# A change to a kernel

A Trainium2 kernel in raw Bass. Each change is traced through the code before it is run; then its result is given, and at the end why.

## The inputs

From the reference program:

~~~python
kernel_name = 'mk_prb_d1_jaxref_r8_51bd08'
~~~

The reference program's inputs, by name, type and shape:

~~~text
L0_attn_x: float32 [16, 256, 128]
L0_attn_W_q: float32 [128, 128]
L0_attn_W_k: float32 [128, 128]
L0_attn_W_v: float32 [128, 128]
L0_attn_W_o: float32 [128, 128]
L0_attn_gn_weight: float32 [128]
L0_attn_gn_bias: float32 [128]
L0_ffn_norm_w: float32 [128]
L0_ffn_w_macro: float32 [4, 128]
L0_ffn_w_micro: float32 [4, 2, 128]
L0_ffn_w1: float32 [8, 256, 128]
L0_ffn_w2: float32 [8, 128, 256]
~~~

## The kernel

This version passes the check below. Parts that the changes do not touch are left out, as marked.

~~~python
from contextlib import ExitStack
import concourse.bass as bass
from concourse import mybir
F32 = mybir.dt.float32
F32R = mybir.dt.float32r
ALU = mybir.AluOpType
ACT = mybir.ActivationFunctionType
AX_X = mybir.AxisListType.X
P = 128
B, T, D = 16, 256, 128
H = 16
DH = D // H
GH = 4
G = H // GH
TB = T // P
ITEM = 512
TI = ITEM // P
NI = B * T // ITEM
SLOTS = 2 * NI
E = 8
NG, PG = 4, 2
F = 256
FC = F // P
K = E * FC
LAG = 3
RING = 4
NR = NG + E
# ... lines 28 to 35 stand in the diff
                  ("qdecay", GH * T), ("kdecay", T), ("kdecay_tok", P), ("qdecay_plain", P),
                  ("headmask", P), ("causal", P), ("headmean", P)):
    CONST[_name] = (_at, _at + _w)
# ... lines 39 to 46 stand in the diff
GN_OPS = 10
def constants():
    import numpy as np
    c = np.zeros((P, NCONST), np.float32)
    def put(name, a):
        lo, hi = CONST[name]
        c[:, lo:hi] = np.asarray(a, np.float64).reshape(a.shape[0], -1)
# ... lines 54 to 56 left out
    t = np.arange(T)[None, :]
# ... lines 58 to 62 left out
    put("kdecay_tok", (g ** -np.arange(P)[None, :]).T)
# ... lines 64 to 67 left out
    put("qdecay_plain", q[:, P:T])
    put("earlier", np.tile((np.arange(NG)[:, None] > np.arange(NG)[None, :]).astype(float)[None], (P, 1, 1)))
    put("wins_needed", np.tile(np.arange(NG)[None] - 1.0, (P, 1)))
    put("minus_half", np.full((P, 8), -0.5))
# ... lines 72 to 77 stand in the diff
    eng.wait_ge(sem, value)
def program(nc, x, w_q, w_k, w_v, w_o, gn_weight, gn_bias, norm_w, w_macro, w_micro, w1, w2, const, out):
    z_dram = nc.dram_tensor("z_rounds", (2 * NI * ITEM, D), F32, kind="Internal").ap()
    xa_dram = nc.dram_tensor("x_plus_attn", (B * T, D), F32, kind="Internal").ap()
    c_dram = nc.dram_tensor("combine", (SLOTS * E * TI, P), F32, kind="Internal").ap()
    x_rows = x.rearrange("b t d -> (b t) d")
    out_rows = out.rearrange("b t d -> (b t) d")
    def item_rows(rows, i):
        return rows[bass.ds(i * ITEM, ITEM), :].rearrange("(t p) d -> p t d", p=P)
    def batch_rows(rows, b):
        return rows[bass.ds(b * T, T), :].rearrange("(t p) d -> p t d", p=P)
    with ExitStack() as ctx:
        def sb(name, shape, dt=F32):
            return ctx.enter_context(nc.sbuf_tensor(name, shape, dt))
        def bank(name):
            return ctx.enter_context(nc.psum_tensor(name, [P, 512], F32))
        def sem(name):
            return ctx.enter_context(nc.semaphore(name))
        cst = sb("cst", [P, NCONST])
        def const_of(name):
            return cst[:, CONST[name][0]:CONST[name][1]]
        ident = const_of("ident")
        vecs = sb("vecs", [P, 3])
# ... lines 101 to 106 stand in the diff
        w1hi = sb("w1hi", [P, K, P], F32R)
# ... lines 108 to 121 stand in the diff
        rstd = sb("rstd", [P, TI])
        zhi = sb("zhi", [P, 2, ITEM], F32R)
        zlo = sb("zlo", [P, 2, ITEM], F32R)
        lgT = sb("lgT", [P, ITEM])
        logit = sb("logit", [P, TI, NR])
        rt = sb("rt", [P, 24, TI * NG])
        beats = sb("beats", [P, 3, TI, NG, NG])
        combine = sb("combine_tok", [P, NG, PG, TI])
        combine_T = sb("combine_T", [E * TI, P])
        cbc = sb("cbc", [P, 2, E, ITEM])
        hf = sb("hf", [P, RING, ITEM])
# ... lines 133 to 139 left out
        xt = sb("xt", [P, TB, D])
# ... lines 141 to 155 left out
        ynT = sb("ynT", [P, T])
        xa_out = sb("xa_out", [P, TB, D])
        up = [bank(f"up{n}") for n in range(2)]
        down = [bank(f"down{n}") for n in range(2)]
        m0, m1, pp, yy = bank("m0"), bank("m1"), bank("pp"), bank("yy")
        wbank = up + down
# ... lines 162 to 172 stand in the diff
        s_base = sem("s_base")
# ... lines 174 to 179 stand in the diff
        s_whi = sem("s_whi")
        s_wlo = sem("s_wlo")
        s_ln = sem("s_ln")
        s_ln_step = sem("s_ln_step")
        s_ln_var = sem("s_ln_var")
        s_ln_pow = sem("s_ln_pow")
# ... lines 186 to 225 left out
        s_gn_ms = sem("s_gn_ms")
        s_gn_pow = sem("s_gn_pow")
        s_yn = sem("s_yn")
# ... lines 229 to 237 stand in the diff
                slot(it * 2 + 1, 1, second=True)
                slot(it * 2 + 2, 0, second=True)
            for i in range(SLOTS - 1 - 2 * pairs_alone, SLOTS - 1):
                slot(i, i % 2, second=True)
            slot(SLOTS - 1, 1, second=True, last=True)
# ... lines 243 to 278 stand in the diff
                    sp.wait_ge(s_xa_stored, (i - NI) * 32 + 32)
                    sp.dma_start(xa_in[:], item_rows(xa_dram, i - NI)).then_inc(s_xa_in, 16)
            def finish_store(i, second):
                if second:
                    sp.wait_ge(s_fin_out, at(i - NI, 1, 1))
                else:
                    sp.wait_ge(s_fin_sum, at(i, 1, 1))
                dst = item_rows(out_rows, i - NI) if second else item_rows(z_dram, i + NI)
                sp.dma_start(dst, res[:]).then_inc(s_z_stored, 16)
# ... lines 288 to 294 stand in the diff
                    sp.wait_ge(s_xT, at(i, 1, 1))
                    if first:
                        sp.wait_ge(s_z_stored, 16)
                    sp.dma_start(xt[:], batch_rows(z_dram, i + 1)).then_inc(s_xt, 16)
# ... lines 299 to 318 stand in the diff
        def _(pe):
            pe.wait_ge(s_const0, 16)
            def weights(n):
# ... lines 322 to 340 stand in the diff
                pe.wait_ge(s_zn, at(j, 1, 1))
                wait(pe, s_cT_sb, at(j, 1, 0))
                for t in range(TI):
                    mm = pe.transpose(pp[:, t * P:(t + 1) * P], zn[:, t, :], ident)
                mm.then_inc(s_zT, 1)
            def prep_logits(j, par):
                pe.wait_ge(s_zlo, at(j, 1, 1))
                pe.matmul(pp[:, :], rhi[:], zhi[:, par, :], start=True, stop=False)
                pe.matmul(pp[:, :], rlo[:], zhi[:, par, :], start=False, stop=False)
                pe.matmul(pp[:, :], rhi[:], zlo[:, par, :], start=False, stop=True).then_inc(s_lgT, 1)
            def prep_logits_back(j):
                pe.wait_ge(s_lgT_sb, at(j, 1, 1))
                for t in range(TI):
                    mm = pe.transpose(pp[:, t * P:(t + 1) * P], lgT[:, t * P:(t + 1) * P], ident)
                mm.then_inc(s_logit, 1)
            def prep_combine(j):
                pe.wait_ge(s_router, at(j, ROUTER_OPS, ROUTER_OPS))
                pe.transpose(pp[0:E * TI, 0:P], combine[:].rearrange("p g k t -> p (g k t)"), ident)\
                    .then_inc(s_cT, 1)
            def expert_up(i, par, k):
                if k == 0:
                    pe.wait_ge(s_zlo, at(i, 1, 1))
                wait(pe, s_hhi, at(i, K, k - 1))
# ... lines 364 to 366 left out
                pe.matmul(o, w1hi[:, k, :], zlo[:, par, :], start=False, stop=True).then_inc(s_up, 1)
            def expert_down(i, k):
                e, first = k // FC, k % FC == 0
                pe.wait_ge(s_hlo, at(i, K, k + 1))
                if first:
                    wait(pe, s_prod, at(i, E, e - 1))
# ... lines 373 to 375 left out
                pe.matmul(o, w2hi[:, k, :], hlo[:, k % RING, :], start=False, stop=not first)\
                    .then_inc(s_down, 1)
            def finish(i, par):
                pe.wait_ge(s_acc, at(i, E - 1, E - 1))
                pe.wait_ge(s_logit_sb, min(i + 3, SLOTS) if isinstance(i, int) else at(i, 1, 3))
                for t in range(TI):
                    mm = pe.transpose(pp[:, t * P:(t + 1) * P], acc[:, par, t * P:(t + 1) * P], ident)
                mm.then_inc(s_fin, 1)
            def ret_transpose(i):
                if isinstance(i, int) and i == 0:
                    pe.wait_ge(s_ln, 1)
# ... lines 387 to 393 stand in the diff
            def ret_qk(i):
                pe.wait_ge(s_xT_sb, at(i, 1, 1))
                pe.matmul(m1[:, 0:T], wT[:, 0, :], xT[:], start=True, stop=True)
                pe.matmul(m1[:, T:2 * T], wT[:, 1, :], xT[:], start=True, stop=True).then_inc(s_qk, 1)
            def ret_vk(i):
                for t in range(TB):
                    mm = pe.matmul(m0[:, t * T:(t + 1) * T], xT[:, t * P:(t + 1) * P],
                                   wT[:, 1:3, :].rearrange("p a n -> p (a n)"), start=True, stop=True)
                mm.then_inc(s_vk, 1)
# ... lines 403 to 407 left out
            def ret_score(i, t, g):
# ... lines 409 to 414 left out
                rows = slice(32 * g, 32 * g + 32)
                pe.matmul(o[:, :], kT[rows, t * P:(t + 1) * P], qblk[rows, :, t * P:(t + 1) * P],
                          start=True, stop=True, tile_position=(32 * g, 0)).then_inc(s_score, 1)
            def ret_av(i, t):
                pe.wait_ge(s_A, at(i, TB * G, (t + 1) * G))
                o = yy[:, t * P:(t + 1) * P]
                if t == 0:
                    wait(pe, s_wo_sb, at(i, 1, 0))
                else:
                    pe.matmul(o, state[:], q1[:], start=True, stop=False, skip_group_check=True)
                for h in range(GH):
                    for g in range(G):
                        mm = pe.matmul(yy[32 * g:32 * g + 32, t * P:(t + 1) * P],
# ... lines 428 to 430 left out
                mm.then_inc(s_av, 1)
            def ret_head_mean(i):
                pe.wait_ge(s_gn, at(i, GN_OPS, 6))
                pe.matmul(yy[:, T:T + 2], const_of("headmean"), ghm[:], start=True, stop=True)\
                    .then_inc(s_gn_ps, 1)
            def ret_out(i):
                pe.wait_ge(s_yn, at(i, 1, 1))
                for t in range(TB):
# ... lines 439 to 460 stand in the diff
                        expert_down(i, k - LAG)
                    elif not first:
                        expert_down(i - 1, k - LAG + K)
                    if k == 0:
                        ret_transpose(i)
                    if k == 1:
                        ret_qk(i)
                    if k == 2:
                        ret_vk(i)
                    if k == 1 and not first:
                        ret_head_mean(i - 1)
                    if k == 4:
# ... lines 473 to 478 stand in the diff
                        if k == 5:
                            prep_logits(i + 1, 1 - par)
                        if k == 6:
                            prep_logits_back(i + 1)
                    if k == 9 and not first:
                        finish(i - 1, 1 - par)
                    if 5 <= k < 5 + TB * G:
                        ret_score(i, (k - 5) // G, (k - 5) % G)
                    if k == 10:
                        ret_av(i, 0)
                    if k == 14:
                        ret_av(i, 1)
                    if k == 13 and not last:
                        if not first:
                            pe.wait_ge(s_fin_sum, at(i, 1, 0))
                        prep_combine(i + 1)
            slots_of(pe, slot)
            for k in range(K - LAG, K):
                expert_down(SLOTS - 1, k)
            ret_head_mean(B - 1)
            ret_out(B - 1)
# ... lines 500 to 523 stand in the diff
                act.wait_ge(s_zT, at(j, 1, 1))
                wait(act, s_up, at(j, K, -K))
                act.activation(zhi[:, par, :], pp[:, :], ACT.Copy, scale=norm_col).then_inc(s_zhi, 1)
# ... lines 527 to 529 left out
            def router_tanh(j):
                act.wait_ge(s_router, at(j, ROUTER_OPS, 5))
                act.activation(rt[:, 6, :], rt[:, 5, :], ACT.Tanh, scale=0.5).then_inc(s_tanh, 1)
                act.activation(rt[:, 7, :], rt[:, 3, :], ACT.Abs).then_inc(s_tanh, 1)
                act.wait_ge(s_tanh, at(j, 3, 2))
                act.activation(rt[:, 8, :], rt[:, 7, :], ACT.Tanh, scale=0.5).then_inc(s_tanh, 1)
            def prep_combine(j):
                act.wait_ge(s_cT, at(j, 1, 1))
                wait(act, s_c_stored, at(j, 16, 0))
                act.activation(combine_T[:], pp[0:E * TI, 0:P], ACT.Copy).then_inc(s_cT_sb, 1)
            def hidden(i, k):
                act.wait_ge(s_up, at(i, K, k + 1))
                wait(act, s_hlo, at(i, K, k + 1 - RING))
                act.activation(hf[:, k % RING, :], up[k % 2][:, :], ACT.Silu).then_inc(s_hf, 1)
                wait(act, s_down, at(i, K, k + 1 - RING))
                act.activation(hhi[:, k % RING, :], up[k % 2][:, :], ACT.Silu).then_inc(s_hhi, 1)
            def ret_xT(i):
                act.wait_ge(s_xT, at(i, 1, 1))
                wait(act, s_vk, at(i, 1, 0))
                act.activation(xT[:], m0[:, 0:T], ACT.Copy).then_inc(s_xT_sb, 1)
            def ret_v(i):
                act.wait_ge(s_vk, at(i, 1, 1))
                wait(act, s_av, at(i, TB, 0))
                for t in range(TB):
                    src = m0[:, t * T + P:(t + 1) * T].rearrange("p (g h d) -> p g h d", g=G, h=GH)
                    flat = vpad[:, t].rearrange("p g h a d -> p g (h a) d")[:, :, ::GH + 1, :]
                    act.activation(flat, src, ACT.Copy).then_inc(s_v_sb, 1)
                act.activation(v0[:], m0[:, P:T], ACT.Copy).then_inc(s_v_sb, 1)
            def ret_norm(i):
                act.wait_ge(s_gn, at(i, GN_OPS, GN_OPS))
# ... lines 560 to 580 stand in the diff
                        ret_xT(i)
                    if k == 2:
# ... lines 583 to 588 stand in the diff
                        if k == 5:
                            prep_logits(i + 1)
                        if k == 8:
                            router_tanh(i + 1)
                        if k == 13:
                            prep_combine(i + 1)
            slots_of(act, slot)
# ... lines 596 to 635 stand in the diff
            dve.memset(rlo[:].bitcast(F32), 0.0).then_inc(s_zero, 1)
            dve.memset(vpad[:].rearrange("p t g h a d -> p (t g h a d)"), 0.0).then_inc(s_zero, 1)
            def prep_mean_square(j):
# ... lines 639 to 641 left out
                dve.tensor_scalar(ms[:, 1, :], ms[:, 0, :], 1.0 / D, RMS_EPS, ALU.mult, ALU.add)\
                    .then_inc(s_ms, 1)
            def prep_low(j, par):
                dve.wait_ge(s_zhi, at(j, 1, 1))
                dve.scalar_tensor_tensor(out=zlo[:, par, :], in0=pp[:, :], scalar=norm_col,
# ... lines 647 to 658 left out
            def router(j, part):
                m = logit[:, :, 0:NG]
                u = logit[:, :, NG:NR].rearrange("p t (g k) -> p t g k", k=PG)
                def need(n):
                    dve.wait_ge(s_router, at(j, ROUTER_OPS, n))
                if part == 0:
# ... lines 665 to 674 left out
                    dve.tensor_tensor(row(5), m, wide(one(0)), ALU.subtract).then_inc(s_router, 1)
# ... lines 676 to 678 left out
                    dve.tensor_tensor(beats[:, 1], beats[:, 0], early, ALU.mult).then_inc(s_router, 1)
                if part == 1:
                    need(6)
                    dve.tensor_tensor(beats[:, 2], beats[:, 1], beats[:, 1].rearrange("p t i j -> p t j i"),
                                      ALU.subtract).then_inc(s_router, 1)
# ... lines 684 to 704 left out
                if part == 3:
                    need(14)
                    dve.tensor_tensor(row(16), row(15), row(10), ALU.mult).then_inc(s_router, 1)
# ... lines 708 to 710 left out
                    dve.tensor_tensor(row(21), row(16), row(12), ALU.mult).then_inc(s_router, 1)
                    need(17)
                    dve.scalar_tensor_tensor(out=one(19), in0=one(17), scalar=TOPK_EPS, in1=one(18),
                                             op0=ALU.mult, op1=ALU.add).then_inc(s_router, 1)
                if part == 4:
                    need(19)
                    dve.tensor_tensor(row(20), row(14), wide(one(19)), ALU.mult).then_inc(s_router, 1)
# ... lines 718 to 720 left out
                    dve.tensor_tensor(row(23), row(21), row(22), ALU.mult).then_inc(s_router, 1)
                    need(22)
                    wait(dve, s_cT, at(j, 1, 0))
                    picked = combine[:].rearrange("p g k t -> p k t g")
                    dve.tensor_tensor(picked[:, 0], row(23), row(4), ALU.mult).then_inc(s_router, 1)
                    need(23)
                    dve.tensor_tensor(picked[:, 1], row(23), picked[:, 0], ALU.subtract)\
                        .then_inc(s_router, 1)
            def low(i, k):
                dve.wait_ge(s_hhi, at(i, K, k + 1))
                wait(dve, s_down, at(i, K, k + 1 - RING))
                dve.tensor_tensor(hlo[:, k % RING, :], hf[:, k % RING, :],
# ... lines 733 to 740 stand in the diff
                    dst = prod[:, e % 2, :]
                dve.tensor_tensor(dst, down[e % 2][:, :], cbc[:, par, e, :], ALU.mult).then_inc(s_prod, 1)
# ... lines 743 to 749 stand in the diff
                if second:
                    dve.wait_ge(s_fin_sum, at(i, 1, 1))
                    dve.wait_ge(s_xa_in, at(i - NI, 16, 16))
                    dve.tensor_tensor(flat, flat, xa_in[:].rearrange("p t d -> p (t d)"), ALU.add)\
                        .then_inc(s_fin_out, 1)
            def ret_qk(i):
                dve.wait_ge(s_qk, at(i, 1, 1))
                wait(dve, s_av, at(i, TB, 0))
                dve.tensor_tensor(qblk[:], m1[:, 0:T].unsqueeze(1).broadcast_to([P, GH, T]),
                                  const_of("qdecay").rearrange("p (h t) -> p h t", h=GH), ALU.mult)\
                    .then_inc(s_qk_sb, 1)
                dve.tensor_tensor(q1[:], m1[:, P:T], const_of("qdecay_plain"), ALU.mult).then_inc(s_qk_sb, 1)
                dve.tensor_tensor(kT[:], m1[:, T:2 * T], const_of("kdecay"), ALU.mult).then_inc(s_qk_sb, 1)
            def ret_k0(i):
                dve.wait_ge(s_v_sb, at(i, V_COPIES, V_COPIES))
                dve.tensor_tensor(k0[:], m0[:, 0:P], const_of("kdecay_tok"), ALU.mult).then_inc(s_k0, 1)
# ... lines 766 to 769 left out
            def ret_mask(i, n):
                dve.wait_ge(s_score, at(i, TB * G, n + 1))
                t, g = n // G, n % G
                src = (m0, m1)[g % 2][:, :].rearrange("p (h q) -> p h q", h=GH)
                dve.tensor_tensor(A[:, t, g], src, const_of("causal").unsqueeze(1).broadcast_to([P, GH, P]),
                                  ALU.mult).then_inc(s_A, 1)
            def ret_stats(i):
                dve.wait_ge(s_av, at(i, TB, TB))
                dve.bn_stats(gst[:], yy[:, 0:T]).then_inc(s_gn, 1)
                dve.wait_ge(s_gn, at(i, GN_OPS, 1))
                me, ve, mo, vo = gst[:, 1:2], gst[:, 2:3], gst[:, 4:5], gst[:, 5:6]
                dve.tensor_scalar(ghm[:, 0:1], me, mo, 0.5, ALU.add, ALU.mult).then_inc(s_gn, 1)
                dve.tensor_tensor(gsq[:, 0:1], me, me, ALU.mult).then_inc(s_gn, 1)
                dve.tensor_scalar(gsq[:, 1:2], ve, vo, 1.0 / T, ALU.add, ALU.mult).then_inc(s_gn, 1)
                dve.wait_ge(s_gn, at(i, GN_OPS, 3))
                dve.scalar_tensor_tensor(out=gsq[:, 2:3], in0=mo, scalar=mo, in1=gsq[:, 0:1],
                                         op0=ALU.mult, op1=ALU.add).then_inc(s_gn, 1)
                dve.wait_ge(s_gn, at(i, GN_OPS, 5))
                dve.scalar_tensor_tensor(out=ghm[:, 1:2], in0=gsq[:, 2:3], scalar=0.5, in1=gsq[:, 1:2],
                                         op0=ALU.mult, op1=ALU.add).then_inc(s_gn, 1)
            def ret_var(i):
                dve.wait_ge(s_gn_ps, at(i, 1, 1))
                dve.tensor_copy(gmv[:], yy[:, T:T + 2]).then_inc(s_gn_mean, 1)
                dve.wait_ge(s_gn_mean, at(i, 1, 1))
                dve.tensor_tensor(gv[:, 0:1], gmv[:, 0:1], gmv[:, 0:1], ALU.mult).then_inc(s_gn, 1)
                dve.wait_ge(s_gn, at(i, GN_OPS, 7))
                dve.scalar_tensor_tensor(out=gv[:, 1:2], in0=gmv[:, 1:2], scalar=LN_EPS, in1=gv[:, 0:1],
                                         op0=ALU.add, op1=ALU.subtract).then_inc(s_gn, 1)
            def ret_affine(i):
                dve.wait_ge(s_gn_pow, at(i, 1, 1))
                dve.tensor_tensor(gv[:, 2:3], gst[:, 0:1], gnw_col, ALU.mult).then_inc(s_gn, 1)
                dve.wait_ge(s_gn, at(i, GN_OPS, 9))
                dve.tensor_tensor(gst[:, 1:2], gmv[:, 0:1], gv[:, 2:3], ALU.mult).then_inc(s_gn_ms, 1)
                dve.wait_ge(s_gn_ms, at(i, 1, 1))
                dve.tensor_tensor(gv[:, 3:4], gnb_col, gst[:, 1:2], ALU.subtract).then_inc(s_gn, 1)
            def ret_residual(i):
                dve.wait_ge(s_wo, at(i, 1, 1))
                dve.wait_ge(s_xres, at(i, 16, 16))
# ... lines 808 to 835 stand in the diff
                        if k >= 4:
                            weigh(i, par, (k - 4) // 2)
                        elif not first:
                            weigh(i - 1, 1 - par, E - 2 + k // 2)
                    if k == 0 and not last:
                        prep_mean_square(i + 1)
                    if k == 1:
                        ret_qk(i)
                    if k == 2 and not first:
                        ret_var(i - 1)
                    if k == 4 and not first:
                        ret_affine(i - 1)
                    if k == 2:
                        ret_k0(i)
                    if k == 4:
                        ret_state(i)
                    if k == 3 and not last:
                        prep_low(i + 1, 1 - par)
                    if k == 7 and not first:
                        ret_residual(i - 1)
                    if 5 <= k < 5 + TB * G:
                        ret_mask(i, k - 5)
                    if not last:
                        if k == 6:
                            prep_logits(i + 1)
                        if 7 <= k < 12:
# ... lines 862 to 869 stand in the diff
            ret_affine(B - 1)
            weigh(SLOTS - 1, 1, E - 2)
            weigh(SLOTS - 1, 1, E - 1)
            ret_residual(B - 1)
            finish(SLOTS - 1, True)
        @block.gpsimd
        def _(pool):
# ... lines 877 to 888 stand in the diff
                else:
                    pool.wait_ge(s_zt, at(j - 2, 16, 16))
                wait(pool, s_zT, at(j, 1, 0))
                pool.tensor_tensor(zn[:], source(j)[:], source(j)[:], ALU.mult).then_inc(s_sq, 1)
            def prep_norm(j):
                pool.wait_ge(s_ms, at(j, 2, 2))
                pool.tensor_tensor(rstd[:], ms[:, 1, :], half[:, 0:TI], ALU.pow).then_inc(s_rstd, 1)
                pool.wait_ge(s_rstd, at(j, 1, 1))
                pool.tensor_tensor(zn[:], source(j)[:], rstd[:].unsqueeze(2).broadcast_to([P, TI, D]), ALU.mult)\
                    .then_inc(s_zn, 1)
            def add(i, par, e):
                pool.wait_ge(s_prod, at(i, E, e + 1))
                if e > 1:
                    pool.wait_ge(s_acc, at(i, E - 1, e - 1))
                pool.tensor_tensor(acc[:, par, :], acc[:, par, :], prod[:, e % 2, :], ALU.add)\
                    .then_inc(s_acc, 1)
# ... lines 905 to 916 stand in the diff
                    add(i - 1, 1 - par, E - 2)
                if not last:
                    prep_norm(i + 1)
                if not first:
                    group_norm(i - 1)
# ... lines 922 to 929 stand in the diff
            add(SLOTS - 1, 1, E - 2)
            add(SLOTS - 1, 1, E - 1)
_INS = ["L0_attn_x", "L0_attn_W_q", "L0_attn_W_k", "L0_attn_W_v", "L0_attn_W_o", "L0_attn_gn_weight",
# ... lines 933 to 950 left out
~~~

## The check

Each version is built for the chip and then run in the instruction-level simulator with its race detector on. The run must end, and the outputs must be finite and agree with the reference within bounds. A version can fail by a data race, a semaphore race, a deadlock, NaN or inf, wrong values, a read of memory that it has not written, or a refusal by the build. The simulator fills memory that was never written with NaN and refuses most reads of bytes that still belong to an earlier tile.

## Change 1, to the kernel above

~~~diff
--- before.py
+++ after.py
@@ -28,8 +28,7 @@
 LN_EPS = 1e-5
 RMS_EPS = 1e-6
 TOPK_EPS = 1e-9
-LNC = NI
-LNT = B * T // P // LNC
+LNBUF = 4
 CONST = {}
 _at = 0
 for _name, _w in (("ident", P), ("earlier", NG * NG), ("wins_needed", NG), ("minus_half", 8),
@@ -39,8 +38,10 @@
     _at += _w
 NCONST = _at
 NFIRST = CONST["qdecay"][0]
+WPROJ = 1 + K // 4
 WGROUPS = 2 + 2 * K // 4
-LN_BEFORE = 3
+LN_OPS = TI + 6
+CBC_PARTS = 4
 ROUTER_OPS = 24
 V_COPIES = 3
 QK_OPS = 3
@@ -72,6 +73,8 @@
     return c
 def at(i, per_slot, nth):
     return i * per_slot + nth
+def block_of(n):
+    return (n - 1 if n < WPROJ else n - WPROJ - 1) * 4
 def wait(eng, sem, value):
     if isinstance(value, int) and value <= 0:
         return
@@ -101,6 +104,7 @@
         norm_col, gnw_col, gnb_col = (vecs[:, n:n + 1] for n in range(3))
         wnat = sb("wnat", [P, 4, D])
         rnat = sb("rnat", [NR, D])
+        spare = sb("spare", [P, 1])
         wT = sb("wT", [P, 4, D])
         rhi = sb("rhi", [P, P], F32R)
         rlo = sb("rlo", [P, P], F32R)
@@ -108,14 +112,14 @@
         w1lo = sb("w1lo", [P, K, P], F32R)
         w2hi = sb("w2hi", [P, K, P], F32R)
         w2lo = sb("w2lo", [P, K, P], F32R)
-        xall = sb("xall", [P, LNC, LNT, D])
+        xln = sb("xln", [P, LNBUF, TI, D])
         w1nat = sb("w1nat", [P, K, D])
         w2nat_sb = sb("w2nat", [P, E, F])
         w2nat = w2nat_sb[:]
         def w2nat_block(c):
             return w2nat_sb[:, c // FC, (c % FC) * P:(c % FC + 1) * P]
-        stats = sb("stats", [P, LNC, LNT, 6])
-        ln = sb("ln", [P, LNC, 6, LNT])
+        stats = sb("stats", [P, TI, 6])
+        ln = sb("ln", [P, 6, TI])
         zt = sb("zt", [P, TI, D])
         zn = sb("zn", [P, TI, D])
         ms = sb("ms", [P, 2, TI])
@@ -162,11 +166,12 @@
         s_const0 = sem("s_const0")
         s_const = sem("s_const")
         s_vecs = sem("s_vecs")
+        s_vecs2 = sem("s_vecs2")
         s_wnat = sem("s_wnat")
         s_rnat = sem("s_rnat")
         s_w1nat = sem("s_w1nat")
         s_w2nat = sem("s_w2nat")
-        s_xall = [sem(f"s_xall{n}") for n in range(LNC)]
+        s_xln = sem("s_xln")
         s_zt = sem("s_zt")
         s_xt = sem("s_xt")
         s_xres = sem("s_xres")
@@ -174,6 +179,7 @@
         s_xa_in = sem("s_xa_in")
         s_cbc = sem("s_cbc")
         s_z_stored = sem("s_z_stored")
+        s_piece_stored = sem("s_piece_stored")
         s_xa_stored = sem("s_xa_stored")
         s_c_stored = sem("s_c_stored")
         s_wtp = sem("s_wtp")
@@ -229,9 +235,14 @@
         s_wo = sem("s_wo")
         s_wo_sb = sem("s_wo_sb")
         s_zero = sem("s_zero")
+        def buf_of(c, par):
+            return xln[:, c] if isinstance(c, int) else xln[:, 1 - par]
         def slots_of(eng, slot, pairs_alone=0):
             slot(0, 0, first=True)
-            with eng.Fori(0, NI // 2) as it:
+            with eng.Fori(0, NI // 4) as it:
+                slot(it * 2 + 1, 1, norm=True)
+                slot(it * 2 + 2, 0, norm=True)
+            with eng.Fori(NI // 4, NI // 2) as it:
                 slot(it * 2 + 1, 1)
                 slot(it * 2 + 2, 0)
             with eng.Fori(NI // 2, NI - 1 - pairs_alone) as it:
@@ -243,36 +254,41 @@
         block = ctx.enter_context(nc.Block())
         @block.sync
         def _(sp):
-            x_pieces = x_rows.rearrange("(c t p) d -> c p t d", c=LNC, p=P)
-            z_pieces = z_dram[0:B * T, :].rearrange("(c t p) d -> c p t d", c=LNC, p=P)
-            sp.dma_start(xall[:, 0], x_pieces[0]).then_inc(s_xall[0], 16)
+            def load_piece(c, par):
+                sp.dma_start(buf_of(c, par), item_rows(x_rows, c)).then_inc(s_xln, 16)
+            def store_piece(c, par):
+                sp.wait_ge(s_ln, at(c, 1, 1))
+                stored = s_z_stored if isinstance(c, int) and c == 0 else s_piece_stored
+                sp.dma_start(item_rows(z_dram, c), buf_of(c, par)).then_inc(stored, 16)
+            load_piece(0, 0)
             sp.dma_start(cst[:, 0:NFIRST], const[:, 0:NFIRST]).then_inc(s_const0, 16)
             for n, w in enumerate((w_q, w_k, w_v, w_o)):
                 sp.dma_start(wnat[:, n, :], w).then_inc(s_wnat, 16)
-            sp.dma_start(xall[:, 1], x_pieces[1]).then_inc(s_xall[1], 16)
+            sp.wait_ge(s_xln, 16)
+            load_piece(1, 0)
             sp.dma_start(cst[:, NFIRST:], const[:, NFIRST:]).then_inc(s_const, 16)
-            for n in range(2, LNC):
-                sp.dma_start(xall[:, n], x_pieces[n]).then_inc(s_xall[n], 16)
+            for c in (2, 3):
+                sp.wait_ge(s_xln, at(c, 16, 0))
+                load_piece(c, 0)
             sp.dma_start(xres[:], batch_rows(x_rows, 0)).then_inc(s_xres, 16)
-            def store_piece(n):
-                sp.wait_ge(s_ln, n + 1)
-                sp.dma_start(z_pieces[n], xall[:, n]).then_inc(s_z_stored, 16)
-            store_piece(0)
-            def load_item(j, stored):
+            store_piece(0, 0)
+            def load_item(j):
                 sp.wait_ge(s_zn, at(j, 1, 0))
-                sp.wait_ge(s_z_stored, stored * 16)
                 sp.dma_start(zt[:], item_rows(z_dram, j)).then_inc(s_zt, 16)
-            def spread(j, par, prods):
+            def spread(j, par, prods, parts=1):
                 sp.wait_ge(s_cT_sb, at(j, 1, 1))
                 rows = c_dram[bass.ds(j * (E * TI), E * TI), :]
                 sp.dma_start(rows, combine_T[:]).then_inc(s_c_stored, 16)
                 wait(sp, s_prod, prods)
                 sp.wait_ge(s_c_stored, at(j, 16, 16))
-                flat = rows.rearrange("(o r) p -> o (r p)", o=1).broadcast_to([P, E * ITEM])
-                sp.dma_start(cbc[:, par].rearrange("p e t -> p (e t)"), flat).then_inc(s_cbc, 16)
-            spread(0, 0, 0)
-            for n in range(1, LN_BEFORE):
-                store_piece(n)
+                flat = rows.rearrange("(o r) p -> o (r p)", o=1)
+                dst = cbc[:, par].rearrange("p e t -> p (e t)")
+                step = E * ITEM // parts
+                for n in range(parts):
+                    cols = slice(n * step, (n + 1) * step)
+                    sp.dma_start(dst[:, cols], flat[:, cols].broadcast_to([P, step])).then_inc(s_cbc, 16)
+            spread(0, 0, 0, CBC_PARTS)
+            store_piece(1, 0)
             def finish_loads(i, second):
                 sp.dma_start(base[:], item_rows(z_dram, i)).then_inc(s_base, 16)
                 if second:
@@ -288,7 +304,11 @@
             def store_retention(b):
                 sp.wait_ge(s_wo_sb, at(b, 1, 1))
                 sp.dma_start(batch_rows(xa_dram, b), xa_out[:]).then_inc(s_xa_stored, 16)
-            def slot(i, par, first=False, second=False, last=False):
+            def slot(i, par, first=False, norm=False, second=False, last=False):
+                if norm:
+                    rows = item_rows(x_rows, i + 3)
+                    sp.wait_ge(s_piece_stored, at(i, 16, 16))
+                    sp.dma_start(buf_of(i + 3, par), rows).then_inc(s_xln, 16)
                 if not first:
                     finish_loads(i - 1, second)
                 if not last:
@@ -299,20 +319,31 @@
                 if not first:
                     store_retention(i - 1)
                     sp.dma_start(xres[:], batch_rows(x_rows, i)).then_inc(s_xres, 16)
-                if not last and not (isinstance(i, int) and i == SLOTS - 2):
-                    load_item(i + 2, LN_BEFORE if first else LNC + i - 1)
                 if first:
-                    for n in range(LN_BEFORE, LNC):
-                        store_piece(n)
-                else:
+                    store_piece(2, 0)
+                    sp.wait_ge(s_piece_stored, 32)
+                    load_item(2)
+                elif norm:
+                    sp.wait_ge(s_piece_stored, at(i, 16, 32))
+                    load_item(i + 2)
+                elif not last and not (isinstance(i, int) and i == SLOTS - 2):
+                    sp.wait_ge(s_piece_stored, 16 * (NI - 1))
+                    sp.wait_ge(s_z_stored, at(i, 16, 0))
+                    load_item(i + 2)
+                if not first:
                     finish_store(i - 1, second)
+                if first:
+                    store_piece(3, 0)
                 if not last:
                     spread(i + 1, 1 - par, at(i, E, 0))
+                if norm:
+                    store_piece(i + 3, par)
             slots_of(sp, slot, pairs_alone=1)
             store_retention(B - 1)
             finish_loads(SLOTS - 1, True)
             finish_store(SLOTS - 1, True)
-            sp.wait_ge(s_z_stored, 16 * (LNC + SLOTS))
+            sp.wait_ge(s_z_stored, 16 * (1 + SLOTS))
+            sp.wait_ge(s_piece_stored, 16 * (NI - 1))
             sp.wait_ge(s_xa_stored, 16 * B)
             sp.wait_ge(s_c_stored, 16 * SLOTS)
         @block.tensor
@@ -322,19 +353,19 @@
                 o = wbank[n % 4]
                 if n >= 4:
                     pe.wait_ge(s_whi, n - 3)
-                    wait(pe, s_wlo, n - 4)
+                    pe.wait_ge(s_wlo, n - 3)
                 if n == 0:
+                    pe.wait_ge(s_rnat, 32)
+                    mm = pe.transpose(o[:, 0:NR], rnat[:, :], ident[0:NR, 0:NR])
+                elif n == WPROJ:
                     pe.wait_ge(s_wnat, 64)
                     for m in range(4):
                         mm = pe.transpose(o[:, m * P:(m + 1) * P], wnat[:, m, :], ident)
-                elif n == 1:
-                    pe.wait_ge(s_rnat, 32)
-                    mm = pe.transpose(o[:, 0:NR], rnat[:, :], ident[0:NR, 0:NR])
                 else:
-                    pe.wait_ge(s_w1nat if n < 2 + K // 4 else s_w2nat, 16)
+                    pe.wait_ge(s_w1nat if n < WPROJ else s_w2nat, 16)
                     for m in range(4):
-                        c = (n - 2) * 4 + m
-                        src = w1nat[:, c, :] if c < K else w2nat_block(c - K)
+                        c = block_of(n) + m
+                        src = w1nat[:, c, :] if n < WPROJ else w2nat_block(c)
                         mm = pe.transpose(o[:, m * P:(m + 1) * P], src, ident)
                 mm.then_inc(s_wtp, 1)
             def prep_transpose(j, par):
@@ -387,7 +418,7 @@
                 else:
                     pe.wait_ge(s_xt, at(i - 1, 16, 16))
                 wait(pe, s_A, at(i, TB * G, 0))
-                src = xall[:, 0] if isinstance(i, int) and i == 0 else xt
+                src = xln[:, 0] if isinstance(i, int) and i == 0 else xt
                 for t in range(TB):
                     mm = pe.transpose(m0[:, t * P:(t + 1) * P], src[:, t, :], ident)
                 mm.then_inc(s_xT, 1)
@@ -439,22 +470,18 @@
                     mm = pe.matmul(yy[:, T + t * P:T + (t + 1) * P], ynT[:, t * P:(t + 1) * P], wT[:, 3, :],
                                    start=True, stop=True)
                 mm.then_inc(s_wo, 1)
-            for n in range(4):
+            for n in range(WPROJ):
                 weights(n)
             prep_transpose(0, 0)
-            weights(4)
-            weights(5)
             prep_logits(0, 0)
-            weights(6)
-            weights(7)
+            weights(WPROJ)
             prep_logits_back(0)
-            weights(8)
-            weights(9)
-            prep_combine(0)
+            for n in range(WPROJ + 1, WGROUPS):
+                weights(n)
             pe.wait_ge(s_whi, WGROUPS)
-            pe.wait_ge(s_wlo, WGROUPS - 1)
+            pe.wait_ge(s_wlo, WGROUPS)
             pe.wait_ge(s_const, 16)
-            def slot(i, par, first=False, second=False, last=False):
+            def slot(i, par, first=False, norm=False, second=False, last=False):
                 for k in range(K):
                     expert_up(i, par, k)
                     if k >= LAG:
@@ -473,6 +500,8 @@
                         ret_state(i)
                     if k == 6 and not first:
                         ret_out(i - 1)
+                    if k == 2 and first:
+                        prep_combine(0)
                     if not last:
                         if k == 3:
                             prep_transpose(i + 1, 1 - par)
@@ -500,24 +529,23 @@
             finish(SLOTS - 1, 1)
         @block.scalar
         def _(act):
+            act.dma_start(w1nat[:], w1.rearrange("e (c p) d -> p (e c) d", p=P)).then_inc(s_w1nat, 16)
             act.dma_start(rnat[0:NG, :], w_macro).then_inc(s_rnat, 16)
             act.dma_start(rnat[NG:NR, :], w_micro.rearrange("g e d -> (g e) d")).then_inc(s_rnat, 16)
             act.dma_start(vecs[:, 0:1], norm_w.rearrange("(p o) -> p o", o=1)).then_inc(s_vecs, 16)
-            act.dma_start(vecs[:, 1:2], gn_weight.rearrange("(p o) -> p o", o=1)).then_inc(s_vecs, 16)
-            act.dma_start(vecs[:, 2:3], gn_bias.rearrange("(p o) -> p o", o=1)).then_inc(s_vecs, 16)
-            act.dma_start(w1nat[:], w1.rearrange("e (c p) d -> p (e c) d", p=P)).then_inc(s_w1nat, 16)
             act.dma_start(w2nat, w2.rearrange("e d f -> d e f")).then_inc(s_w2nat, 16)
+            act.dma_start(vecs[:, 1:2], gn_weight.rearrange("(p o) -> p o", o=1)).then_inc(s_vecs2, 16)
+            act.dma_start(vecs[:, 2:3], gn_bias.rearrange("(p o) -> p o", o=1)).then_inc(s_vecs2, 16)
             def weights(n):
                 act.wait_ge(s_wtp, n + 1)
                 if n == 0:
-                    dst, src = wT[:].rearrange("p a n -> p (a n)"), wbank[0][:, :]
-                elif n == 1:
                     act.wait_ge(s_zero, 2)
-                    dst, src = rhi[:, 0:NR], wbank[1][:, 0:NR]
+                    dst, src = rhi[:, 0:NR], wbank[0][:, 0:NR]
+                elif n == WPROJ:
+                    dst, src = wT[:].rearrange("p a n -> p (a n)"), wbank[n % 4][:, :]
                 else:
-                    c = (n - 2) * 4
-                    dst = (w1hi[:, c:c + 4, :] if c < K else w2hi[:, c - K:c - K + 4, :])\
-                        .rearrange("p a n -> p (a n)")
+                    c = block_of(n)
+                    dst = (w1hi if n < WPROJ else w2hi)[:, c:c + 4, :].rearrange("p a n -> p (a n)")
                     src = wbank[n % 4][:, :]
                 act.activation(dst, src, ACT.Copy).then_inc(s_whi, 1)
             def prep_high(j, par):
@@ -560,21 +588,18 @@
                 wait(act, s_wo, at(i, 1, 0))
                 act.activation(ynT[:], yy[:, 0:T], ACT.Identity, scale=gv[:, 2:3], bias=gv[:, 3:4])\
                     .then_inc(s_yn, 1)
-            for n in range(4):
+            for n in range(WPROJ):
                 weights(n)
-            act.wait_ge(s_vecs, 48)
+            act.wait_ge(s_vecs, 16)
             prep_high(0, 0)
-            weights(4)
-            weights(5)
             prep_logits(0)
-            weights(6)
-            weights(7)
-            router_tanh(0)
-            weights(8)
-            weights(9)
-            prep_combine(0)
+            weights(WPROJ)
+            for n in range(WPROJ + 1, WGROUPS):
+                weights(n)
+                if n == WPROJ + 1:
+                    router_tanh(0)
             act.wait_ge(s_zero, 3)
-            def slot(i, par, first=False, second=False, last=False):
+            def slot(i, par, first=False, norm=False, second=False, last=False):
                 for k in range(K):
                     hidden(i, k)
                     if k == 0:
@@ -583,6 +608,8 @@
                         ret_v(i)
                     if k == 4 and not first:
                         ret_norm(i - 1)
+                    if k == 2 and first:
+                        prep_combine(0)
                     if not last:
                         if k == 3:
                             prep_high(i + 1, 1 - par)
@@ -596,40 +623,44 @@
             ret_norm(B - 1)
         @block.vector
         def _(dve):
-            ops = LNT + 6
-            def layernorm(c):
+            def layernorm_stats(c, par):
                 def need(n):
-                    dve.wait_ge(s_ln_step, at(c, ops, n))
-                dve.wait_ge(s_xall[c], 16)
-                for t in range(LNT):
-                    dve.bn_stats(stats[:, c, t, :], xall[:, c, t, :]).then_inc(s_ln_step, 1)
-                me, ve, mo, vo = (stats[:, c, :, f] for f in (1, 2, 4, 5))
-                mean2, diff, v2, sq, var, mean = (ln[:, c, f, :] for f in range(6))
-                need(LNT)
+                    dve.wait_ge(s_ln_step, at(c, LN_OPS, n))
+                x = buf_of(c, par)
+                dve.wait_ge(s_xln, at(c, 16, 16))
+                for t in range(TI):
+                    dve.bn_stats(stats[:, t, :], x[:, t, :]).then_inc(s_ln_step, 1)
+                me, ve, mo, vo = (stats[:, :, f] for f in (1, 2, 4, 5))
+                mean2, diff, v2, sq, var, mean = (ln[:, f, :] for f in range(6))
+                need(TI)
                 dve.tensor_tensor(diff, me, mo, ALU.subtract).then_inc(s_ln_step, 1)
                 dve.tensor_tensor(v2, ve, vo, ALU.add).then_inc(s_ln_step, 1)
                 dve.tensor_tensor(mean2, me, mo, ALU.add).then_inc(s_ln_step, 1)
-                need(LNT + 2)
+                need(TI + 2)
                 dve.tensor_tensor(sq, diff, diff, ALU.mult).then_inc(s_ln_step, 1)
                 dve.tensor_scalar(v2, v2, 1.0 / D, LN_EPS, ALU.mult, ALU.add).then_inc(s_ln_step, 1)
-                need(LNT + 5)
+                need(TI + 5)
                 dve.scalar_tensor_tensor(out=var, in0=sq, scalar=0.25, in1=v2, op0=ALU.mult, op1=ALU.add)\
                     .then_inc(s_ln_var, 1)
                 dve.tensor_scalar(mean, mean2, 0.5, None, ALU.mult).then_inc(s_ln_step, 1)
-                need(LNT + 6)
-                dve.wait_ge(s_ln_pow, c + 1)
-                for t in range(LNT):
-                    last = dve.tensor_scalar(xall[:, c, t, :], xall[:, c, t, :], ln[:, c, 5, t:t + 1],
-                                             ln[:, c, 0, t:t + 1], ALU.subtract, ALU.mult)
+            def layernorm_apply(c, par):
+                x = buf_of(c, par)
+                dve.wait_ge(s_ln_step, at(c, LN_OPS, LN_OPS))
+                dve.wait_ge(s_ln_pow, at(c, 1, 1))
+                for t in range(TI):
+                    last = dve.tensor_scalar(x[:, t, :], x[:, t, :], ln[:, 5, t:t + 1],
+                                             ln[:, 0, t:t + 1], ALU.subtract, ALU.mult)
                 last.then_inc(s_ln, 1)
             def weights(n):
                 dve.wait_ge(s_whi, n + 1)
-                c = (n - 2) * 4
-                if n == 1:
-                    dst, src, hi = rlo[:, 0:NR], wbank[1][:, 0:NR], rhi[:, 0:NR]
+                if n == WPROJ:
+                    dst, src, hi = spare[:, 0:1], wbank[n % 4][:, 0:1], wT[:, 0, 0:1]
+                elif n == 0:
+                    dst, src, hi = rlo[:, 0:NR], wbank[0][:, 0:NR], rhi[:, 0:NR]
                 else:
-                    his, los = (w1hi, w1lo) if c < K else (w2hi, w2lo)
-                    dst, hi = (a[:, c % K:c % K + 4, :].rearrange("p a n -> p (a n)") for a in (los, his))
+                    c = block_of(n)
+                    his, los = (w1hi, w1lo) if n < WPROJ else (w2hi, w2lo)
+                    dst, hi = (a[:, c:c + 4, :].rearrange("p a n -> p (a n)") for a in (los, his))
                     src = wbank[n % 4][:, :]
                 dve.tensor_tensor(dst, src, hi.bitcast(F32), ALU.subtract).then_inc(s_wlo, 1)
             dve.memset(rhi[:].bitcast(F32), 0.0).then_inc(s_zero, 1)
@@ -733,8 +764,11 @@
                                   hhi[:, k % RING, :].bitcast(F32), ALU.subtract).then_inc(s_hlo, 1)
             def weigh(i, par, e):
                 dve.wait_ge(s_down, at(i, K, FC * (e + 1)))
+                if isinstance(i, int) and i == 0:
+                    dve.wait_ge(s_cbc, 16 * (e * CBC_PARTS // E + 1))
+                elif e == 0:
+                    dve.wait_ge(s_cbc, at(i, 16, 16 * CBC_PARTS))
                 if e == 0:
-                    dve.wait_ge(s_cbc, at(i, 16, 16))
                     dst = acc[:, par, :]
                 else:
                     wait(dve, s_acc, at(i, E - 1, e - 2) if e >= 2 else at(i, E - 1, 0))
@@ -743,7 +777,7 @@
             def finish(i, second):
                 dve.wait_ge(s_fin, at(i, 1, 1))
                 dve.wait_ge(s_base, at(i, 16, 16))
-                dve.wait_ge(s_z_stored, (i + LNC) * 16)
+                dve.wait_ge(s_z_stored, at(i, 16, 16))
                 flat = res[:].rearrange("p t d -> p (t d)")
                 dve.tensor_tensor(flat, pp[:, :], base[:].rearrange("p t d -> p (t d)"), ALU.add)\
                     .then_inc(s_fin_sum, 1)
@@ -808,28 +842,29 @@
                 wait(dve, s_xa_stored, at(i, 16, 0))
                 dve.tensor_tensor(xa_out[:].rearrange("p t d -> p (t d)"), yy[:, T:2 * T],
                                   xres[:].rearrange("p t d -> p (t d)"), ALU.add).then_inc(s_wo_sb, 1)
-            layernorm(0)
+            layernorm_stats(0, 0)
+            layernorm_apply(0, 0)
             prep_mean_square(0)
             dve.wait_ge(s_zero, 3)
-            for n in range(1, 4):
+            for n in range(WPROJ):
                 weights(n)
-            dve.wait_ge(s_vecs, 48)
+            dve.wait_ge(s_vecs, 16)
             prep_low(0, 0)
-            weights(4)
-            weights(5)
-            layernorm(1)
+            weights(WPROJ)
+            layernorm_stats(1, 0)
             prep_logits(0)
             router(0, 0)
-            weights(6)
+            weights(WPROJ + 1)
             router(0, 1)
-            weights(7)
+            weights(WPROJ + 2)
             router(0, 2)
-            weights(8)
+            weights(WPROJ + 3)
             router(0, 3)
-            weights(9)
             router(0, 4)
-            layernorm(2)
-            def slot(i, par, first=False, second=False, last=False):
+            weights(WPROJ + 4)
+            layernorm_apply(1, 0)
+            dve.wait_ge(s_vecs2, 32)
+            def slot(i, par, first=False, norm=False, second=False, last=False):
                 for k in range(K):
                     low(i, k)
                     if k % 2 == 0:
@@ -862,8 +897,14 @@
                             router(i + 1, k - 7)
                     if k == 9 and not first:
                         finish(i - 1, second)
-                    if first and k >= 4 and k % 2 == 1 and LN_BEFORE + (k - 5) // 2 < LNC:
-                        layernorm(LN_BEFORE + (k - 5) // 2)
+                    if first and k == 5:
+                        layernorm_stats(2, par)
+                    if first and k == 7:
+                        layernorm_apply(2, par)
+                    if (first or norm) and k == 9:
+                        layernorm_stats(3 if first else i + 3, par)
+                    if (first or norm) and k == 12:
+                        layernorm_apply(3 if first else i + 3, par)
                 ret_stats(i)
             slots_of(dve, slot)
             ret_var(B - 1)
@@ -877,12 +918,11 @@
             half = const_of("minus_half")
             pool.wait_ge(s_const0, 16)
             def layernorm(c):
-                pool.wait_ge(s_ln_var, c + 1)
-                pool.wait_ge(s_ln_step, at(c, LNT + 6, LNT + 6))
-                pool.tensor_tensor(ln[:, c, 0, :], ln[:, c, 4, :], half[:, 0:LNT], ALU.pow)\
-                    .then_inc(s_ln_pow, 1)
+                pool.wait_ge(s_ln_var, at(c, 1, 1))
+                pool.wait_ge(s_ln_step, at(c, LN_OPS, LN_OPS))
+                pool.tensor_tensor(ln[:, 0, :], ln[:, 4, :], half[:, 0:TI], ALU.pow).then_inc(s_ln_pow, 1)
             def source(j):
-                return xall[:, j] if isinstance(j, int) and j < 2 else zt
+                return xln[:, j] if isinstance(j, int) and j < 2 else zt
             def prep_square(j):
                 if isinstance(j, int) and j < 2:
                     pool.wait_ge(s_ln, j + 1)
@@ -905,12 +945,11 @@
             layernorm(0)
             prep_square(0)
             prep_norm(0)
-            for c in range(1, LN_BEFORE):
-                layernorm(c)
+            layernorm(1)
             def group_norm(b):
                 pool.wait_ge(s_gn, at(b, GN_OPS, 8))
                 pool.tensor_tensor(gst[:, 0:1], gv[:, 1:2], half[:, 0:1], ALU.pow).then_inc(s_gn_pow, 1)
-            def slot(i, par, first=False, second=False, last=False):
+            def slot(i, par, first=False, norm=False, second=False, last=False):
                 if not last:
                     prep_square(i + 1)
                 if not first:
@@ -922,8 +961,10 @@
                 if not first:
                     add(i - 1, 1 - par, E - 1)
                 for e in range(1, E - 2):
-                    if first:
-                        layernorm(LN_BEFORE + e - 1)
+                    if first and e == 1:
+                        layernorm(2)
+                    if (first or norm) and e == 3:
+                        layernorm(3 if first else i + 3)
                     add(i, par, e)
             slots_of(pool, slot)
             group_norm(B - 1)
~~~

### Trace

1. Hunks, in order.
 - Constants: `LNBUF = 4`, `WPROJ = 1 + 16//4 = 5`, `WGROUPS = 10`, `LN_OPS = 10`, `CBC_PARTS = 4`, and the helper `block_of`.
 - Buffers: `xall` becomes `xln` with four 512-row buffers. `stats` and `ln` become single buffers, and `spare` is new.
 - Semaphores: `s_vecs2`, `s_xln` and `s_piece_stored` are new.
 - `slots_of`: the first loop splits into `norm` slots 1..4 and plain slots 5..8.
 - SP: piece loads and stores, `load_item` waits, `cbc` filled in four DMAs, new end waits.
 - PE, ACT, DVE: weight groups reordered (router 0, w1 1..4, projections 5, w2 6..9). `prep_combine(0)` moves to slot 0, k == 2.
 - DVE and Pool: layernorm split into stats and apply; pieces 2 and 3 run in slot 0 and pieces 4..7 in slots 1..4. `weigh` and `finish` get new waits.

2. Space and shapes. `xall` held 8·4·128·4 = 16384 bytes per partition and `xln` holds 8192, so the total falls. `block_of` gives 0, 4, 8, 12 for n = 1..4 and again for n = 6..9. All w1 and w2 blocks are covered.

3. Do the weight banks stay ordered? PE group n ≥ 4 waits `s_whi >= n-3` and `s_wlo >= n-3`, so both readers of group n-4 are done. DVE now increments `s_wlo` for every n. For n = 5 it subtracts into `spare`, reading `wT[:, 0, 0:1]` after `s_whi >= 6`. These operands are legal: one PSUM input and one SBUF input. Before slot 0, PE waits for 10 on both semaphores.

4. Can the prologue lock? PE runs groups 0..4, transpose, logits, group 5, logits back, then 6..9. ACT runs 0..4, high, logits, 5, 6, tanh, 7..9. Tanh needs `s_router >= 5`, which comes from DVE `router(0, 0)`. DVE reaches that after `weights(5)` and `layernorm_stats(1)`. DVE `weights(7)` needs ACT group 7, which follows tanh and so only needs router part 0. No cycle appears.

5. `prep_combine(0)` at k = 2: PE waits for router 24, which DVE finishes before its `weights(9)`. PE already needed that group. `prep_transpose(1)` at k = 3 waits `s_cT_sb >= 1`, so `pp` is not overwritten before ACT copies it. DVE needs `cbc` at k = 4, and SP can supply it without any slot 0 layernorm.

6. Piece loads. The first four are serialised by `s_xln` waits of 16, 32 and 48. Slot 1 has par 1 and loads piece 4 into buffer 0. Piece 0 is stored (`s_z_stored >= 16` in slot 0), PE has read it (`s_xT >= 1`), and Pool finished earlier through `s_zn >= 2`. Slot 2 loads piece 5 into buffer 1 after `s_piece_stored >= 48`. Slot 3 waits 64 for piece 4 and slot 4 waits 80 for piece 5. Each overwritten piece has been stored.

7. Item loads. Slot 0 waits 32 with only pieces 1 and 2 issued. Slot 1 waits 48 and slot 4 waits 96. Slot 5 waits 112 = 16·7 and `s_z_stored >= 80`, which is piece 0 plus finishes 0..3. `finish(i)` waits 16(i+1), so `res` is free. The end waits are 16·17 and 112. All these counts are exact.

8. Layernorm with single `ln`. `layernorm_stats(c+1)` follows `layernorm_apply(c)` on DVE. Pool writes row 0 only after `s_ln_var` of the new piece, which is issued behind that apply. In slot 0, Pool runs `layernorm(2)` before `add(0, 1)` and `layernorm(3)` before `add(0, 3)`. DVE has stats at k = 5 and 9, and apply at k = 7 and 12. `weigh` e = 4 at k = 12 needs only two adds, so nothing blocks.

9. Vectors: `norm_col` is guarded by `s_vecs >= 16` with one DMA. The gn columns are guarded by `s_vecs2 >= 32` with two DMAs. Both are exact.

10. The four `cbc` DMAs of `spread(0, 0, 0, CBC_PARTS)` share `s_cbc`, with no wait between them. Part n covers columns 1024n..1024n+1023, which are experts 2n and 2n+1. DVE waits `16 * (e * CBC_PARTS // E + 1)`: 16 for e = 0, 1, then 32 for e = 2, 3, then 48 for e = 4, 5. Can 16 be met while part 0 is incomplete? The Trainium skill's DMA page says that in-flight DMAs sharing a semaphore can fill each other's count, and that completion is not FIFO per issuing engine. The partial thresholds therefore do not prove that the named part landed. The earlier code's `s_z_stored >= 16` with three stores issued has the same form, so the semaphore checker's treatment of it is uncertain.

11. Who waits for part 3, experts 6 and 7? Slot 0 calls `weigh(0, 0, e)` at k = 4, 6, ..., 14, which gives e = 0..5 only. Experts 6 and 7 come from `weigh(i - 1, 1 - par, E - 2 + k // 2)` at k = 0 and 2 of slot 1. Slot 1 is inside `eng.Fori`, where `i` is `it*2 + 1`, a loop value. `buf_of` depends on that value not being an int. Then `isinstance(i, int) and i == 0` is false, and `elif e == 0` is false as well. So neither call waits on `s_cbc`.

12. Does something else cover it? The last DVE wait on `s_cbc` is 48, at slot 0, k = 14. The next is 80, from `weigh(1, 1, 0)` at slot 1, k = 4, after both reads. `weigh` e = 6 waits `s_down >= 14`, a PE increment made before PE's slot 1 `ret_transpose` waits `s_xt`. No other engine waits on `s_cbc`. In the old code, the single DMA was fully awaited at e = 0. Now `dve.tensor_tensor(dst, down[e % 2][:, :], cbc[:, par, e, :], ALU.mult)` reads bytes of part 3 with no edge from its write. Even if same-queue completion order is assumed, 48 accounts for parts 0..2 only.

13. Later slots: slot 1 waits 80 = 4 + 1 transfers, and slot 2 waits 96. `spread(2)` waits `s_prod >= 8` and a combine produced after DVE's wait for 80, so the refill is ordered.

14. Forecast: weights, piece buffers and layernorm appear sound. The leading fault is the unguarded DVE read of `cbc[:, 0, 6]` in slot 1, which is missing its wait on every schedule. In simulated time the DMA would usually have landed, so values would likely be right and the race detector is what should object. The shared-count waits of step 10 rank second, as a possible semaphore race. A detector that credits every increment already landed at a wait could let both through.

Verdict before the run: it fails with a data race (chance of passing: 34 in 100).

### Result

The version failed with a semaphore race.

~~~text
SemaphoreRace: DVE (I-4383) waits for semaphore $114 s_cbc >= 16, which can be met by SP (I-71) (incremented it to 16) and also by SP (I-74) (incremented it to 64): on hardware the wait may pass after either.
~~~

## Trying a fix

Step 10 found this fault: I-4383 is `weigh(0, 0, 0)` waiting for 16 on `s_cbc`, while SP's I-71 (to 16) and I-74 (to 64) are parts 0 and 3 of `spread`. Each part needs its own semaphore; step 11's missing wait for part 3 is mended too.

~~~diff
--- before.py
+++ after.py
@@ -179,4 +179,5 @@
         s_xa_in = sem("s_xa_in")
         s_cbc = sem("s_cbc")
+        s_cbc_part = [sem(f"s_cbc_part{n}") for n in range(CBC_PARTS)]
         s_z_stored = sem("s_z_stored")
         s_piece_stored = sem("s_piece_stored")
@@ -287,5 +288,6 @@
                 for n in range(parts):
                     cols = slice(n * step, (n + 1) * step)
-                    sp.dma_start(dst[:, cols], flat[:, cols].broadcast_to([P, step])).then_inc(s_cbc, 16)
+                    filled = s_cbc_part[n] if parts > 1 else s_cbc
+                    sp.dma_start(dst[:, cols], flat[:, cols].broadcast_to([P, step])).then_inc(filled, 16)
             spread(0, 0, 0, CBC_PARTS)
             store_piece(1, 0)
@@ -766,7 +768,9 @@
                 dve.wait_ge(s_down, at(i, K, FC * (e + 1)))
                 if isinstance(i, int) and i == 0:
-                    dve.wait_ge(s_cbc, 16 * (e * CBC_PARTS // E + 1))
+                    dve.wait_ge(s_cbc_part[e * CBC_PARTS // E], 16)
+                    if e == E - 3:
+                        dve.wait_ge(s_cbc_part[CBC_PARTS - 1], 16)
                 elif e == 0:
-                    dve.wait_ge(s_cbc, at(i, 16, 16 * CBC_PARTS))
+                    dve.wait_ge(s_cbc, at(i, 16, 0))
                 if e == 0:
                     dst = acc[:, par, :]
~~~

Each part of slot 0 now has one semaphore and one increment of 16. The wait for part 3 at e = 5 precedes both slot 1 reads. Later fills start `s_cbc` from zero, so slot i waits for 16·i, and `spread(i + 1)` is ordered behind that wait through the router. Four semaphores are added after eight were removed and three added. The remaining risk is a fault in the piece buffers or another shared count that this one hid. Chance of passing: 82 in 100.

The patched version passed the check.

The run confirms that one semaphore per part, with part 3 awaited before slot 1, passes the check; it was not run on a chip. The patch cures the fault and keeps the four-way fill. It orders slightly more than the reads need: the e = 5 multiply reads part 2 yet also waits for part 3. That wait could stand after slot 0's k loop. The printed lines make I-4383 likely, not certain, to be `weigh(0, 0, 0)`: e = 1 also waits for 16. The part 3 wait was not tested alone.

## Why change 1 failed

The deciding rule is that an increment which a wait does not count, but which can fill its count, must be ordered after that wait, or after the increments that the wait counts. The increments of parts 1 to 3 were ordered after neither. The rule rests on the page cited in step 10: a DMA's 16 is made of single increments from engines that finish independently. Before the change, one DMA filled `cbc` per item, and the next fill was issued behind DVE's wait for the current one. A chip would be harmed too, since DVE could multiply by `cbc` columns that have not landed.

The trace in hindsight. Step 10 reached the real cause, asked whether 16 can be met early and cited the right rule. It then left the checker's treatment "uncertain" by analogy with `s_z_stored >= 16`, and step 14 ranked it second. That the earlier wait passed could not excuse this one: there `spread(0, 0, 0)`, with its wait for `s_c_stored`, stood between the first store and the others, while no wait stands between the four fills. The check lists a semaphore race as a failure separate from a data race, and the doubtful wait comes at slot 0, k == 4, before the read that step 14 put first. The verdict's "data race" therefore named the wrong failure.

The second fault, in steps 11 and 12, follows from the printed code, but the failing run stopped earlier and no run showed it. The patched version does not have it, because `dve.wait_ge(s_cbc_part[CBC_PARTS - 1], 16)` stands in slot 0.

Step 12 argues its `s_down` point for e = 6. For e = 7, `s_down >= 16` comes after PE's `s_xt` wait, so that point holds only for e = 6.

To carry over. When one DMA is split into several in flight and the consumer waits for partial counts, check that no increment of another part can fill a partial count. A semaphore per part does this, and so does issuing the next part only after the wait or after the earlier part has completed. One wait for the full count, here 64 at e = 0, is also safe, so the fix section's "Each part needs its own semaphore" holds only while DVE waits part by part. Check also that the last part is awaited before its first reader, including readers in the next loop slot.
